# A change to a kernel

A Trainium2 kernel in raw Bass. Each change is traced through the code before it is run; then its result is given, and at the end why.

## The inputs

From the reference program:

~~~python
kernel_name = 'mk_conv_attn_hybrid_d2_conv_nhwc256_r2_33e697'
~~~

The reference program's inputs, by name, type and shape:

~~~text
x: float32 [4, 32, 32, 128]
L0_conv_W_up: float32 [512, 128]
L0_conv_conv_w: float32 [256, 1, 4]
L0_conv_conv_b: float32 [256]
L0_conv_Wq: float32 [64, 4, 4]
L0_conv_Wk: float32 [64, 4, 4]
L0_conv_Wv: float32 [64, 4, 4]
L0_conv_W_i: float32 [8, 768]
L0_conv_b_i: float32 [8]
L0_conv_W_f: float32 [8, 768]
L0_conv_b_f: float32 [8]
L0_conv_norm_w: float32 [256]
L0_conv_skip: float32 [256]
L0_conv_W_down: float32 [128, 256]
L1_attn_fc_w: float32 [128, 128]
L1_attn_fc_b: float32 [128]
L1_attn_score_w: float32 [128]
L1_ffn_Wr: float32 [128, 8]
L1_ffn_br: float32 [8]
L1_ffn_ln_g: float32 [8, 128]
L1_ffn_ln_b: float32 [8, 128]
L1_ffn_W1: float32 [8, 128, 512]
L1_ffn_b1: float32 [8, 512]
L1_ffn_W2: float32 [8, 512, 128]
L1_ffn_b2: float32 [8, 128]
~~~

## The kernel

This version passes the check below. Parts that the changes do not touch are left out, as marked.

~~~python
from contextlib import ExitStack
import concourse.bass as bass
from concourse import mybir
ALU = mybir.AluOpType
ACT = mybir.ActivationFunctionType
AX = mybir.AxisListType
F32 = mybir.dt.float32
BF16 = mybir.dt.bfloat16
I32 = mybir.dt.int32
U32 = mybir.dt.uint32
P = 128
B = 4
C = 128
S = 1024
T = S // P
N = B * P
TOK = B * S
INNER = 256
HALVES = INNER // P
NH = 8
DH = INNER // NH
HPH = NH // HALVES
DE = DH + 1
BH = B * NH
CONV = 4
E = 8
F = 512
FK = F // P
SUBS = 1
ROWS = SUBS * P
REGION = TOK + ROWS
XW = C + 2
MOE_TILES = 2 * TOK // ROWS + E
UNROLL = 8
OUTS = 4
# ... lines 36 to 41 stand in the diff
LN_EPS = 1e-5
ROW_EPS = 1e-6
def bc(ap, axis, n):
    shape = list(ap.shape)
    shape.insert(axis, n)
    return ap.unsqueeze(axis).broadcast_to(shape)
class Ring:
    FIRST = ["xm0", "xm1"]
    KV = ["k0", "v0", "k1", "v1", "k2", "v2", "k3", "v3"]
    STEP = [("score", -3), ("st0", 0), ("st1", 0), ("hnT", -2),
# ... lines 52 to 55 left out
            ("xm0", 3), ("xm1", 3), ("z0", 0), ("z1", 0), ("fc", -2), ("logit", -3)]
    def __init__(self, prologue):
        names = [(n, None) for n in prologue]
        names += [(n, t) for t in range(2) for n in self.FIRST]
# ... lines 60 to 70 stand in the diff
        return n % 2, n // 2
def block_kernel(nc, a, out):
    ctx = ExitStack()
    with ctx:
        def sb(name, shape, dt=F32):
            return ctx.enter_context(nc.sbuf_tensor(name, shape, dt))
# ... lines 77 to 79 left out
        def sem(name):
            if name not in sems:
                sems[name] = ctx.enter_context(nc.semaphore(name))
            return sems[name]
        xs = nc.dram_tensor("expert_rows", [E * REGION + ROWS, XW], F32).ap()
# ... lines 85 to 87 left out
        ident = sb("ident", [P, P])
        ident_b = sb("ident_b", [P, P], BF16)
        maskneg = sb("maskneg", [P, B, P], BF16)
        before = sb("before", [P, P], BF16)
# ... lines 92 to 98 left out
        mhalf = sb("mhalf", [P, N // P * 8])
        causal4 = sb("causal4", [P, B, B])
        region0 = sb("region0", [P, E])
        dest = sb("dest", [P, B, 2])
# ... lines 103 to 109 stand in the diff
        wqkv_n = sb("wqkv_n", [P, 3, HALVES, 4])
        bd = sb("bd", [P, HALVES, P])
# ... lines 112 to 134 left out
        gr = sb("gr", [C, B])
        xm2 = [sb(f"xm{i}", [P, HALVES, B, CONV - 1 + P]) for i in range(2)]
        cacc = sb("cacc", [P, HALVES, B, P])
# ... lines 138 to 140 left out
        qT2 = [sb(f"qT{i}", [P, HALVES, B, P]) for i in range(2)]
# ... lines 142 to 162 left out
        KVm = sb("KVm", [P, HALVES * B, HPH * DE])
# ... lines 164 to 166 left out
        dsq = sb("dsq", [P, 2, B, HPH, DH])
# ... lines 168 to 173 left out
        rs1 = sb("rs1", [P, B])
# ... lines 175 to 183 left out
        st3 = sb("st3", [P, B, 6])
        mv3 = sb("mv3", [P, B, 2])
        rs3 = sb("rs3", [P, B])
        v2 = sb("v2", [P, B])
        rs4 = sb("rs4", [P, B])
        xt = sb("xt", [P, B, C])
# ... lines 190 to 198 left out
        wk = sb("wk", [P, 2, B])
        wks = sb("wks", [P, B])
        tmpk = sb("tmpk", [P, 2, B, E])
        pos = sb("pos", [P, B, E])
        offs = sb("offs", [P, E])
# ... lines 204 to 228 stand in the diff
                {3: "p a b -> p (a b)", 4: "p a b c -> p (a b c)", 5: "p a b c d -> p (a b c d)"}[len(buf.shape)])
            n = 1
# ... lines 231 to 233 left out
            if len(shape) == 3:
                return v.rearrange("p (a b) -> p a b", a=shape[1])
# ... lines 236 to 241 stand in the diff
        wup_n = over(hn, 0, P, 4, C)
        wdn_n = over(hn, 4 * C, C, INNER)
        fcw_n = over(hn, 4 * C + INNER, C, C)
        bdT = over(osb, 0, P, 3, HALVES, P)
# ... lines 246 to 254 stand in the diff
        xeT = over(osb, 0, C, WBUFS, ROWS)
        w1f = [over(buf, F * i, C, F) for buf in (D, xact2[0]) for i in range(2)]
        ysum = over(qpT, 0, P, OUTS, SUBS, C)
        ya = [over(xT, 2 * B * C * i, P, 2 * B * C) for i in range(4)]
# ... lines 259 to 266 left out
        pO = [pb(f"pO{i}", [P, 512]) for i in range(2)]
# ... lines 268 to 271 left out
        def claim(eng, t, name):
            bank, n = use(t, name)
            if n > 0:
                eng.wait_ge(sem(f"general{bank}_read"), n)
            return pG[bank], sem(f"general{bank}_written")
        def arrived(eng, t, name):
            bank, n = use(t, name)
            eng.wait_ge(sem(f"general{bank}_written"), n + 1)
            return pG[bank], sem(f"general{bank}_read")
        def taken(eng, t, name):
            bank, n = use(t, name)
            eng.wait_ge(sem(f"general{bank}_read"), n + 1)
        def filled(eng, t, name):
            bank, n = use(t, name)
            eng.wait_ge(sem(f"general{bank}_written"), n + 1)
# ... lines 287 to 292 stand in the diff
        @block.sync
        def _(sp):
# ... lines 295 to 299 left out
            with nc.allow_non_contiguous_dma(reason="small weights, once"):
# ... lines 301 to 312 left out
                ] + [(bif[NH * b:NH * b + NH, k:k + 1], g(("L0_conv_b_i", "L0_conv_b_f")[k], "(h a) -> h a", a=1))
                     for b in range(B) for k in range(2)]:
                    sp.dma_start(dst, src).then_inc(sem("vectors_loaded"), 16)
            sp.dma_start(b2b[:, :, :], a["L1_ffn_b2"].unsqueeze(0).broadcast_to([P, E, C])).then_inc(sem("b2_loaded"), 16)
            sp.dma_start(w1[:, :, :], a["L1_ffn_W1"].rearrange("e d f -> d e f")).then_inc(sem("w1_loaded"), 16)
# ... lines 318 to 343 stand in the diff
            for u in range(UNROLL):
                sp.wait_ge(sem(f"y_sent{u}"), 16 * SUBS * ROUNDS)
            for t in range(T):
                sp.dma_start(ya[t], y2.rearrange("(t p kb) c -> t p kb c", kb=2 * B, p=P)[t]
                             ).then_inc(sem(f"y_loaded{t}"), 16)
        @block.scalar
        def _(act):
# ... lines 351 to 362 left out
            for i in range(8):
                bank, read = arrived(act, None, f"x{i}")
                nc.scalar.activation(xT[:, i // 2, 512 * (i % 2):512 * (i % 2) + 512], bank[:, :],
                                     ACT.Copy).then_inc(read, 1)
            bank, read = arrived(act, None, "wup")
            nc.scalar.activation(wupT[:, :, :].rearrange("p o c -> p (o c)"), bank[:, :], ACT.Copy).then_inc(read, 1)
            bank, read = arrived(act, None, "wdn")
            nc.scalar.activation(wdnT[:, :, :].rearrange("p o c -> p (o c)"), bank[:, 0:256],
                                 ACT.Copy).then_inc(read, 1)
            bank, read = arrived(act, None, "fcw")
            nc.scalar.activation(fcwT[:, :], bank[:, 0:C], ACT.Copy).then_inc(read, 1)
            def first_tap(t, f):
# ... lines 375 to 377 left out
                nc.scalar.activation(cacc[:, f], xm2[t % 2][:, f, :, 0:P], ACT.Identity, bias=vecs[:, 0, f:f + 1],
                                     scale=convw[:, f, 0:1]).then_inc(sem("tap0_done"), 1)
            def xm_copy(t, f):
# ... lines 381 to 383 left out
                nc.scalar.activation(xm2[t % 2][:, f, :, CONV - 1:], bank[:, :].rearrange("p (b i) -> p b i", b=B),
                                     ACT.Copy).then_inc(read, 1)
# ... lines 386 to 427 left out
            def q_copy(t):
                for f in range(HALVES):
                    bank, read = arrived(act, t, f"q{f}")
                    nc.scalar.activation(qT2[t % 2][:, f].rearrange("p b i -> p (b i)"), bank[:, :], ACT.Copy,
                                         scale=DH ** -0.5).then_inc(read, 1)
            def gate_exps(t):
# ... lines 434 to 441 left out
                nc.scalar.activation(gm2[:, 1, :], fmin[:, :], ACT.Exp, scale=-1.0).then_inc(sem("gm2_done"), 1)
            def gtok_copy(t):
                bank, read = arrived(act, t, "gtok")
                after(act, "norm_taken", 2 * (t - 1))
                nc.scalar.activation(gtok2[t % 2][:, 0].rearrange("p b h -> p (b h)"), bank[:, 0:BH],
                                     ACT.Copy).then_inc(sem("gscale_ready"), 1)
                nc.scalar.activation(gtok2[t % 2][:, 1].rearrange("p b h -> p (b h)"), bank[:, BH:2 * BH],
                                     ACT.Copy).then_inc(read, 1)
# ... lines 450 to 454 left out
            def out_copy(t, f):
                act.wait_ge(sem("half_ready"), 2 * t + f + 1)
                after(act, "hn_ready", 2 * (t - 1) + f + 1)
                for k in range(2):
                    nc.scalar.activation(osb[:, f, 2 * k:2 * k + 2].rearrange("p b h d -> p (b h d)"),
                                         pO[k][:, 0:2 * HPH * DE], ACT.Copy).then_inc(sem("half_copied"), 1)
            def square(t, f):
                act.wait_ge(sem("half_copied"), 4 * t + 2 * f + 2)
                nc.scalar.activation(dsq[:, f], osb[:, f, :, :, 0:DH], ACT.Square).then_inc(sem("dsq_done"), 1)
            def attn_rows(s):
                act.wait_ge(sem("bias1_made"), s + 1)
                for b in range(B):
                    nc.scalar.activation(hnm2[s % 2][:, b, :], x12[s % 2][:, b, :], ACT.Identity, bias=nb1[:, b:b + 1],
                                         scale=rs1[:, b:b + 1]).then_inc(sem("h1_ready"), 1)
            def route_rows(s):
                act.wait_ge(sem("bias3_made"), s + 1)
                after(act, "rows_scaled_out", B * s)
                for b in range(B):
                    nc.scalar.activation(xt[:, b, :], x_tok[:, b, s, :], ACT.Identity, bias=nb3[:, b:b + 1],
# ... lines 474 to 486 stand in the diff
                nc.scalar.activation(hnmT[:, :, :].rearrange("p b i -> p (b i)"), bank[:, :], ACT.Copy
                                     ).then_inc(read, 1)
            def attn_tanh(s):
                bank, read = arrived(act, s, "fc")
                nc.scalar.activation(qat[:, :, :].rearrange("p b i -> p (b i)"), bank[:, :], ACT.Tanh,
                                     bias=fcb[:, 0:1]).then_inc(read, 1)
            def attn_exp(s):
                act.wait_ge(sem("wat_ready"), s + 1)
                nc.scalar.activation(wat[:, :, :], wat[:, :, :], ACT.Exp).then_inc(sem("wat_exp"), 1)
            def rows_turned(s):
                bank, read = arrived(act, s, "tT")
                nc.scalar.activation(xtT[:, :, :].rearrange("p b i -> p (b i)"), bank[:, :], ACT.Copy
                                     ).then_inc(read, 1)
            def route_exp(s):
                act.wait_ge(sem("pex_ready"), s + 1)
                nc.scalar.activation(pex[:, :, :], pex[:, :, :], ACT.Exp).then_inc(sem("pex_exp"), 1)
# ... lines 503 to 521 left out
            def step(t):
# ... lines 523 to 585 left out
                if now or two:
                    nc.scalar.preload_act_table_set("natural_log_exp_and_others")
                if now:
                    square(t, 1)
# ... lines 590 to 597 stand in the diff
                if not (isinstance(r, int) and r == 0 and u < 2):
                    act.wait_ge(sem("result_ready"), i - 1)
# ... lines 600 to 615 left out
            act.wait_ge(sem("stored"), 16 * T)
        @block.tensor
        def _(pe):
            mm, tr = nc.tensor.matmul, nc.tensor.transpose
# ... lines 620 to 636 left out
            tr(bank[:, 0:C], fcw_n[:, :], ident[:, :]).then_inc(written, 1)
# ... lines 638 to 742 left out
                last.then_inc(sem("state_used"), 1)
# ... lines 744 to 750 left out
                    last.then_inc(sem("half_ready"), 1)
            def state(t, b):
                if b == 0:
                    pe.wait_ge(sem("vs_ready"), t + 1)
# ... lines 755 to 760 left out
            def attn_turn(s):
                bank, written = claim(pe, s, "hnT")
                pe.wait_ge(sem("h1_ready"), B * s + B)
                for b in range(B):
                    last = tr(bank[:, P * b:P * b + P], hnm2[s % 2][:, b, :], ident[:, :])
                last.then_inc(written, 1)
            def attn_fc(s):
                bank, written = claim(pe, s, "fc")
                taken(pe, s, "hnT")
                mm(bank[:, :], fcwT[:, :], hnmT[:, :, :].rearrange("p b i -> p (b i)"), start=True,
                   stop=True).then_inc(written, 1)
            def attn_score(s):
                bank, written = claim(pe, s, "score")
                taken(pe, s, "fc")
                for b in range(B):
                    last = mm(bank[:, b:b + 1], qat[:, b, :], scw[:, :], start=True, stop=True)
                last.then_inc(written, 1)
            def rows_turn(s):
                bank, written = claim(pe, s, "tT")
                pe.wait_ge(sem("xt_ready"), B * s + B)
                for b in range(B):
                    last = tr(bank[:, P * b:P * b + P], xt[:, b, :], ident[:, :])
                last.then_inc(written, 1)
            def logits(s):
                bank, written = claim(pe, s, "logit")
                taken(pe, s, "tT")
                for b in range(B):
                    last = mm(bank[:, E * b:E * b + E], xtT[:, b, :], wr[:, :], start=True, stop=True)
                last.then_inc(written, 1)
            def counts(s):
# ... lines 791 to 801 left out
            def turn_heads(s, f):
                bank, written = claim(pe, s, f"y{f}")
                pe.wait_ge(sem("hn_ready"), 2 * s + f + 1)
                for b in range(B):
                    last = tr(bank[:, P * b:P * b + P],
                              hn[:, b, HPH * f:HPH * f + HPH, :].rearrange("p h d -> p (h d)"), ident[:, :])
                last.then_inc(written, 1)
            def down(s):
# ... lines 810 to 819 left out
            pe.wait_ge(sem("pool_tables_made"), 1)
# ... lines 821 to 830 left out
            def step(t):
# ... lines 832 to 899 left out
                    up(t, 2, ("z0", "z1"))
                if two:
# ... lines 902 to 909 stand in the diff
                    pe.wait_ge(sem("inputs_ready"), UNROLL * r + u - 1)
                for j in range(SUBS):
                    last = tr(pG[u % 2][:, P * j:P * j + P], xin[u // 4][:, u % 4, j, 0:C], ident[:, :])
                last.then_inc(sem("rows_turned"), 1)
# ... lines 914 to 924 left out
            def result(r, u, e):
# ... lines 926 to 948 left out
            pe.wait_ge(sem("experts_packed"), 1)
            pe.wait_ge(sem("w2_loaded"), 16 * E)
            turn_in(0, 0)
            turn_in(0, 1)
            round_(0, True)
# ... lines 954 to 960 stand in the diff
            made = [0]
            def chain(ins):
                made[0] += 1
                ins.then_inc(sem("dve_chain"), 1)
                dve.wait_ge(sem("dve_chain"), made[0])
# ... lines 966 to 968 left out
            chain(v.memset(vext2[0][:, :, :, :], 1.0))
# ... lines 970 to 976 stand in the diff
                dve.wait_ge(sem(f"general{bank}_read"), n + 1)
# ... lines 978 to 984 left out
            for w in range(3):
                for f in range(HALVES):
                    v.tensor_tensor(bdT[:, w, f, :].rearrange("p (n d) -> p n d", d=4),
                                    block4[:, :].rearrange("p (n d) -> p n d", d=4),
                                    bc(wqkv_n[:, w, f, :], 1, 32), ALU.mult).then_inc(sem("bdT_made"), 1)
# ... lines 990 to 1004 left out
            v.tensor_scalar(gr[:, :], bank[:, 0:B], GN_EPS, None, ALU.add).then_inc(read, 1)
            dve.wait_ge(sem("gr_done"), 1)
# ... lines 1007 to 1100 left out
            def norm_a(t, f):
                o = osb[:, f]
                dve.wait_ge(sem("half_copied"), 4 * t + 2 * f + 2)
# ... lines 1104 to 1113 left out
            def norm_b(t, f):
                dve.wait_ge(sem("dsq_done"), 2 * t + f + 1)
                v.tensor_reduce(var[:, f], dsq[:, f], AX.X, ALU.add).then_inc(sem("norm_chain"), 1)
                dve.wait_ge(sem("norm_chain"), 4 * (2 * t + f) + 4)
                v.tensor_tensor(var[:, f], var[:, f], nsq[:, f], ALU.add).then_inc(sem("var_c"), 1)
            def norm2(t, f):
                dve.wait_ge(sem("rstd_ready"), 2 * t + f + 1)
                v.tensor_tensor(hn[:, :, HPH * f:HPH * f + HPH, :], osb[:, f, :, :, 0:DH], bc(var[:, f], 3, DH), ALU.mult
                                ).then_inc(sem("hn_ready"), 1)
            def gated(s, f):
# ... lines 1124 to 1131 left out
            def row(t, b):
                return x_tok[:, b, t, :]
            def residual(s):
                for k in range(2):
                    bank, read = arrived(dve, s, f"down{k}")
                    v.tensor_tensor(x12[s % 2][:, 2 * k:2 * k + 2, :], x_tok[:, 2 * k:2 * k + 2, s, :], bank[:, 0:2 * C].rearrange(
                        "p (b c) -> p b c", b=2), ALU.add).then_inc(read, 1)
            def residual_stats(s):
# ... lines 1140 to 1148 left out
                v.tensor_scalar(rs1[:, :], mv1[:, :, 1], LN_EPS, None, ALU.add).then_inc(sem("var1_ready"), 1)
            def attn_bias(s):
                dve.wait_ge(sem("rs1_ready"), s + 1)
                v.scalar_tensor_tensor(nb1[:, :], mv1[:, :, 0], -1.0, rs1[:, :], ALU.mult, ALU.mult
                                       ).then_inc(sem("bias1_made"), 1)
            def softmax_in(s):
# ... lines 1155 to 1164 left out
            def softmax_out(s):
# ... lines 1166 to 1173 left out
            def mix(s):
# ... lines 1175 to 1182 left out
            def mix_stats(s):
# ... lines 1184 to 1191 left out
                v.tensor_scalar(rs3[:, :], mv3[:, :, 1], LN_EPS, None, ALU.add).then_inc(sem("var3_ready"), 1)
            def route_bias(s):
                dve.wait_ge(sem("rs3_ready"), s + 1)
# ... lines 1195 to 1201 left out
            def route_logits(s):
                bank, read = arrived(dve, s, "logit")
                v.tensor_tensor(lg[:, :, :], bank[:, 0:B * E].rearrange("p (b e) -> p b e", b=B), bc(brb[:, :], 1, B),
                                ALU.add).then_inc(read, 1)
            def router(s):
                taken(dve, s, "logit")
                v.tensor_reduce(lmax[:, :], lg[:, :, :], AX.X, ALU.max).then_inc(sem("rank_chain"), 1)
                other = bc(lg[:, :, :], 2, E)
                own = bc(lg[:, :, :], 3, E)
                v.tensor_tensor(cmp[:, :, :, :], other, own, ALU.is_gt).then_inc(sem("rank_chain"), 1)
# ... lines 1212 to 1223 left out
                v.tensor_reduce(rank[:, :, :], cmp[:, :, :, :], AX.X, ALU.add).then_inc(sem("rank_chain"), 1)
                dve.wait_ge(sem("rank_chain"), 6 * s + 6)
                for k in range(2):
                    v.tensor_scalar(oh[:, k], rank[:, :, :], float(k), None, ALU.is_equal).then_inc(sem("oh_done"), 1)
                v.tensor_scalar(selb[:, :, :], rank[:, :, :], 1.5, None, ALU.is_lt).then_inc(sem("sel_ready"), 1)
            def places(s):
                bank, read = arrived(dve, s, "count")
                v.tensor_tensor(pos[:, :, :], bank[:, 0:B * E].rearrange("p (b e) -> p b e", b=B),
                                bc(offs[:, :], 1, B), ALU.add).then_inc(sem("route_chain"), 1)
                dve.wait_ge(sem("route_chain"), 7 * s + 1)
                v.tensor_tensor(offs[:, :], offs[:, :], bank[:, B * E:B * E + E], ALU.add).then_inc(read, 1)
            def places_out(s):
# ... lines 1236 to 1242 left out
                v.tensor_reduce(wk[:, :, :], tmpk[:, :, :, :], AX.X, ALU.add).then_inc(sem("route_chain"), 1)
                dve.wait_ge(sem("route_chain"), 7 * s + 3)
# ... lines 1245 to 1258 stand in the diff
                                oh[:, :, :, :].rearrange("p k b e -> p k (b e)"),
                                bc(pos[:, :, :].rearrange("p b e -> p (b e)"), 1, 2), ALU.mult
                                ).then_inc(sem("route_chain"), 1)
# ... lines 1262 to 1268 stand in the diff
            for f in range(HALVES):
                conv(0, f)
# ... lines 1271 to 1275 left out
            def step(t):
# ... lines 1277 to 1350 left out
                if one:
                    residual_stats(t - 1)
# ... lines 1353 to 1384 stand in the diff
                v.tensor_scalar(xeT[:, u % WBUFS, :], pG[u % 2][:, 0:ROWS], lngbT[:, bass.ds(e, 1)],
                                lngbT[:, bass.ds(e + E, 1)], ALU.mult, ALU.add).then_inc(sem("rows_scaled"), 1)
                v.tensor_copy(w1f[u % WBUFS][:, :], w1[:, bass.ds(e, 1), :].rearrange("p e f -> p (e f)")
# ... lines 1388 to 1390 left out
            def y_out(r, u, e):
                i = UNROLL * r + u
                dve.wait_ge(sem("result_ready"), i + 1)
                if not (isinstance(r, int) and r == 0 and u < OUTS):
                    dve.wait_ge(sem(f"y_sent{(u - OUTS) % UNROLL}"), 16 * SUBS * (r + (0 if u < OUTS else 1)))
# ... lines 1396 to 1403 left out
            def round_(r, more):
                behind = dve.value_load(doneby[0:1, bass.ds(r, 1)], min_val=0, max_val=E ** UNROLL - 1)
                packed = dve.value_load(ahead[0:1, bass.ds(r, 1)], min_val=0, max_val=E ** UNROLL - 1)
                for u in range(UNROLL):
                    e = (packed >> (EBITS * u)) & (E - 1)
                    if u + 2 < UNROLL:
                        inputs(r, u + 2, e)
                    elif more:
                        inputs(r + 1, u + 2 - UNROLL, e)
                    if u > 0:
# ... lines 1414 to 1438 stand in the diff
                                ).then_inc(sem("sum_a"), 1)
                dve.wait_ge(sem("sum_a"), t + 1)
# ... lines 1441 to 1443 left out
        def _(pool):
            g = nc.gpsimd
            made = [0]
            def chain(ins):
                made[0] += 1
                ins.then_inc(sem("pool_chain"), 1)
                pool.wait_ge(sem("pool_chain"), made[0])
            def select(ap, pattern, op, fill, base, cm):
                return g.affine_select(ap, ap, pattern, op, fill, base, cm)
            chain(g.memset(ident[:, :], 0.0))
            select(ident[:, :], [[1, P]], ALU.not_equal, 1.0, 0, -1).then_inc(sem("ident_made"), 1)
# ... lines 1455 to 1473 left out
            g.tensor_tensor(centre[:, :], centre[:, :], ident[:, :], ALU.add).then_inc(sem("centre_made"), 1)
# ... lines 1475 to 1490 left out
            chain(select(lower8[:, :, :], [[1, E], [-1, E]], ALU.is_ge, 0.0, -1, 0))
            chain(g.memset(causal4[:, :, :], 1.0))
            chain(select(causal4[:, :, :], [[1, B], [-1, B]], ALU.is_ge, 0.0, 0, 0))
            chain(g.iota(iota8[:, :], [[REGION, E]], 0, 0))
# ... lines 1495 to 1510 stand in the diff
                if t > 0:
                    filled(pool, t - 1, "st3")
                w = gtok2[t % 2][:, 0].rearrange("p b h -> p (b h)")
                g.tensor_tensor(vs[:, :, :, :].rearrange("p b h d -> p (b h) d"),
                                vext2[t % 2][:, :, :, :].rearrange("p b h d -> p (b h) d"), bc(w, 2, DE), ALU.mult
                                ).then_inc(sem("vs_ready"), 1)
# ... lines 1517 to 1522 left out
            def masked_state(t):
                taken(pool, t, "st3")
                pool.wait_ge(sem("state_used"), 2 * t + 2)
# ... lines 1526 to 1528 left out
            def rsqrt(ap, n, ready, count, done):
                pool.wait_ge(sem(ready), count)
                g.tensor_tensor(ap, ap, mhalf[:, 0:n], ALU.pow).then_inc(sem(done), 1)
            def scatter(s, choices):
                pool.wait_ge(sem("slots_ready"), s + 1)
                pool.wait_ge(sem("row_part"), 2 * (s + 1))
                pool.wait_ge(sem("rows_scaled_out"), B * (s + 1))
# ... lines 1536 to 1542 stand in the diff
                after(pool, "rows_scaled_out", B * s)
                g.tensor_tensor(rs4[:, :], v2[:, :], mhalf[:, 0:B], ALU.pow).then_inc(sem("rs4_ready"), 1)
            def head_rstd(t, f):
                rsqrt(var[:, f].rearrange("p b h -> p (b h)"), B * HPH, "var_c", 2 * t + f + 1, "rstd_ready")
            def step(t):
# ... lines 1548 to 1561 left out
                if four:
                    scatter(t - 4, (1,))
                if now:
                    skipped(t)
                if one:
# ... lines 1567 to 1574 stand in the diff
                    pool.sem_inc(sem("waits_apart"), 1)
                for j in range(SUBS):
                    g.indirect_dma_start(
                        y2, bass.IndirectOffsetOnAxis(xin[u // 4][:, u % 4, j, C + 1:C + 2].bitcast(U32), 0),
                        yout[:, u % OUTS, j, :], None, bounds_check=2 * TOK - 1, oob_is_err=False
                    ).then_inc(sem(f"y_sent{u}"), 16)
# ... lines 1581 to 1604 left out
~~~

## The check

Each version is built for the chip and then run in the instruction-level simulator with its race detector on. The run must end, and the outputs must be finite and agree with the reference within bounds. A version can fail by a data race, a semaphore race, a deadlock, NaN or inf, wrong values, a read of memory that it has not written, or a refusal by the build. The simulator fills memory that was never written with NaN and refuses most reads of bytes that still belong to an earlier tile. The race detector takes semaphore waits and drains, with what follows from them, as order. Queue order serves between TensorE's matmuls and transposes, except in the row-tile case below; on another engine it does not order a compute instruction's write after an earlier compute instruction's read, whatever the distance. It also counts as data races, when nothing orders them, two engines on one PSUM bank and 32-partition quadrant, reads included; two matmuls from different row tiles of one tiling mode into one bank and quadrant; and two Pool instructions in which different Q7 cores both read or both write the same 16 partitions, the cores being counted from each operand's start partition. A wait on an engine's compute instruction covers its earlier compute instructions. Most reads of SBUF or PSUM bytes last written under another tensor's name are refused, padding included.

## Change 1, to the kernel above

~~~diff
--- before.py
+++ after.py
@@ -36,6 +36,13 @@
 WBUFS = 4
 EBITS = 3
 ROUNDS = MOE_TILES // UNROLL
+SEEN = T - 2
+EARLY = 2
+assert UNROLL * EARLY <= 2 * B * (SEEN + 1) - E + 1
+PACKS = 2 * ROUNDS + 3
+DRAIN = [("score", 5), ("hnT", 6), ("count", 4), ("y0", 7), ("y1", 7), ("fc", 6), ("down0", 7), ("down1", 7),
+         ("score", 6), ("tT", 5), ("logit", 5), ("hnT", 7), ("fc", 7), ("score", 7), ("count", 5), ("tT", 6),
+         ("logit", 6), ("count", 6), ("tT", 7), ("logit", 7), ("count", 7)]
 SKIP = 1 << 20
 NEG = -1.0e30
 GN_EPS = 1e-5
@@ -60,11 +67,12 @@
         names += [(n, 0) for n in self.KV + ["gateT", "q0", "q1"]]
         names += [(n, 2) for n in self.FIRST]
         names += [(n, 0) for n in ("uq0", "uq1", "gtok")]
-        for t in range(T + 4):
+        for t in range(T):
             for n, lag in self.STEP:
                 if 0 <= t + lag < T and not (n in ("st0", "st1", "st2", "st3") and t == T - 1):
                     if (n, t + lag) not in names:
                         names.append((n, t + lag))
+        names += DRAIN
         self.place = {key: i for i, key in enumerate(names)}
     def use(self, t, name):
         n = self.place[(name, t)]
@@ -103,7 +111,10 @@
         tail = sb("tail", [P, XW])
         hsum = sb("hsum", [96, NH], BF16)
         iota8 = sb("iota8", [P, 8], I32)
-        iotat = sb("iotat", [1, MOE_TILES], I32)
+        iotap = sb("iotap", [P, 2], I32)
+        place = sb("place", [P, 2])
+        first = sb("first", [P, 1])
+        weave = sb("weave", [P, PACKS])
         wupT = sb("wupT", [C, 4, P])
         wdnT = sb("wdnT", [P, HALVES, C])
         fcwT = sb("fcwT", [C, C])
@@ -204,25 +215,21 @@
         slotf = sb("slotf", [P, 2, B])
         slot = sb("slot", [P, 2, B], I32)
         xrow = sb("xrow", [P, B, 2, XW])
-        cnt = sb("cnt", [1, E])
-        tls = sb("tls", [1, E])
-        tlsi = sb("tlsi", [1, E], I32)
-        tend = sb("tend", [1, E])
-        tbeg = sb("tbeg", [1, E])
-        eones = sb("eones", [1, E])
-        til = sb("til", [1, MOE_TILES])
-        tef = sb("tef", [1, MOE_TILES])
-        trf = sb("trf", [1, MOE_TILES])
+        tls = sb("tls", [P, E])
+        tlsi = sb("tlsi", [P, E], I32)
+        tend = sb("tend", [P, E])
+        tbeg = sb("tbeg", [P, E])
+        tdone = sb("tdone", [P, E])
+        eones = sb("eones", [P, E])
+        past = sb("past", [P, E])
+        ina = sb("ina", [P, E])
+        rowt = sb("rowt", [P, E])
+        passed = sb("passed", [P, 1])
+        expert = sb("expert", [P, 2])
+        beyond = sb("beyond", [P, 1])
+        start = sb("start", [P, 2])
         firstrow = sb("firstrow", [1, MOE_TILES], I32)
-        tex = sb("tex", [1, 1 + MOE_TILES + 2])
-        texi = sb("texi", [1, 3], I32)
-        ydig = sb("ydig", [1, ROUNDS, UNROLL])
-        doneff = sb("doneff", [1, ROUNDS])
-        doneby = sb("doneby", [1, ROUNDS], I32)
-        power = sb("power", [1, UNROLL])
-        digits = sb("digits", [1, ROUNDS, UNROLL])
-        aheadf = sb("aheadf", [1, ROUNDS])
-        ahead = sb("ahead", [1, ROUNDS], I32)
+        packs = sb("packs", [1, PACKS], I32)
         tailrow = sb("tailrow", [1, E], I32)
         def over(buf, lo, *shape):
             flat = buf[:] if len(buf.shape) == 2 else buf[:].rearrange(
@@ -236,6 +243,8 @@
             if len(shape) == 4:
                 return v.rearrange("p (a b c) -> p a b c", a=shape[1], b=shape[2])
             return v
+        def side(s):
+            return 1 if s in (T - 3, T - 1) else 0
         centre = over(hnm2[1], 0, P, P)
         block4 = over(hnm2[1], P, P, P)
         avg4 = over(hnm2[1], 2 * P, P, P)
@@ -246,9 +255,9 @@
         wg_n = over(dsq, 0, 2 * NH, 3 * INNER)
         lngb_n = over(dsq, 3 * INNER, 2 * E, C)
         b1n = over(xrow, 0, E, F)
-        past = over(qT2[0], 0, 1, MOE_TILES, E)
-        ina = over(dsq, 0, 1, MOE_TILES, E)
-        rowt = over(cacc, 0, 1, MOE_TILES, E)
+        xrows = [xrow, over(KVm, 0, P, B, 2, XW)]
+        slots = [slot, over(KVm, B * 2 * XW, P, 2, B).bitcast(I32)]
+        ahead, doneby, ends = packs[:, 0:ROUNDS], packs[:, ROUNDS:2 * ROUNDS], packs[:, 2 * ROUNDS:PACKS]
         xin = [over(vs, 0, P, 4, SUBS, XW), over(vext2[0], 0, P, 4, SUBS, XW)]
         hidT = [over(sz, 0, P, FK, ROWS), over(sx, 0, P, FK, ROWS)]
         yout = over(yT, 0, P, OUTS, SUBS, C)
@@ -287,6 +296,13 @@
         def after(eng, name, count):
             if count > 0:
                 eng.wait_ge(sem(name), count)
+        def row_free(eng, s):
+            if s == T - 3:
+                eng.wait_ge(sem("state_used"), 2 * T)
+            elif s > 0:
+                for k in range(2):
+                    for b in range(B):
+                        eng.wait_ge(sem(f"scattered{k}{b}"), 16 * (s - 1 if s > T - 3 else s))
         def g(src, pat=None, **kw):
             return a[src].rearrange(pat, **kw) if pat else a[src]
         block = ctx.enter_context(nc.Block())
@@ -318,26 +334,37 @@
             for e in range(E):
                 sp.dma_start(w2[:, e, :, :], a["L1_ffn_W2"][e].rearrange("(k p) d -> p k d", p=P)
                              ).then_inc(sem("w2_loaded"), 16)
+            def load(i, u):
+                row = sp.value_load(firstrow[0:1, bass.ds(i, 1)], min_val=0, max_val=E * REGION)
+                sp.dma_start(xin[u // 4][:, u % 4], xs[bass.ds(row, ROWS), :].rearrange("(j p) c -> p j c", p=P)
+                             ).then_inc(sem(f"rows_loaded{u}"), 16)
+            sp.wait_ge(sem("firsts_listed"), 1)
+            for k in range(2):
+                for b in range(B):
+                    sp.wait_ge(sem(f"scattered{k}{b}"), 16 * (SEEN + 1))
+            filled(sp, T - 2, "st3")
+            sp.wait_ge(sem("half_ready"), 2 * (T - 1))
+            sp.wait_ge(sem("vs_ready"), T - 1)
+            for u in range(UNROLL):
+                load(u, u)
             sp.wait_ge(sem("tails_known"), 1)
-            sp.wait_ge(sem("pool_tables_made"), 1)
+            sp.wait_ge(sem("tail_made"), 1)
             for e in range(E):
                 row = sp.value_load(tailrow[0:1, e:e + 1], min_val=0, max_val=E * REGION - ROWS)
                 sp.dma_start(xs[bass.ds(row, ROWS), :].rearrange("(j p) c -> p j c", p=P), bc(tail[:, :], 1, SUBS)
                              ).then_inc(sem("tails_written"), 16)
             sp.dma_start(xs[E * REGION:E * REGION + ROWS, :].rearrange("(j p) c -> p j c", p=P),
                          bc(tail[:, :], 1, SUBS)).then_inc(sem("tails_written"), 16)
+            for r in range(1, EARLY):
+                for u in range(UNROLL):
+                    sp.wait_ge(sem(f"y_sent{u}"), 16 * SUBS * r)
+                    load(r * UNROLL + u, u)
             sp.wait_ge(sem("tails_written"), 16 * (E + 1))
             for k in range(2):
                 for b in range(B):
                     sp.wait_ge(sem(f"scattered{k}{b}"), 16 * T)
-            sp.wait_ge(sem("table_made"), 1)
-            def load(i, u):
-                row = sp.value_load(firstrow[0:1, bass.ds(i, 1)], min_val=0, max_val=E * REGION)
-                sp.dma_start(xin[u // 4][:, u % 4], xs[bass.ds(row, ROWS), :].rearrange("(j p) c -> p j c", p=P)
-                             ).then_inc(sem(f"rows_loaded{u}"), 16)
-            for u in range(UNROLL):
-                load(u, u)
-            with sp.Fori(1, ROUNDS) as r:
+            sp.wait_ge(sem("rest_listed"), 1)
+            with sp.Fori(EARLY, ROUNDS) as r:
                 for u in range(UNROLL):
                     sp.wait_ge(sem(f"y_sent{u}"), 16 * SUBS * r)
                     load(r * UNROLL + u, u)
@@ -474,13 +501,10 @@
                                          scale=rs3[:, b:b + 1]).then_inc(sem("xt_ready"), 1)
             def send_rows(s):
                 act.wait_ge(sem("rs4_ready"), s + 1)
-                if s > 0:
-                    for k in range(2):
-                        for b in range(B):
-                            act.wait_ge(sem(f"scattered{k}{b}"), 16 * s)
+                row_free(act, s)
                 act.wait_ge(sem("xt_ready"), B * s + B)
                 for b in range(B):
-                    nc.scalar.activation(xrow[:, b, :, 0:C], bc(xt[:, b, :], 1, 2), ACT.Copy, scale=rs4[:, b:b + 1]
+                    nc.scalar.activation(xrows[side(s)][:, b, :, 0:C], bc(xt[:, b, :], 1, 2), ACT.Copy, scale=rs4[:, b:b + 1]
                                          ).then_inc(sem("rows_scaled_out"), 1)
             def attn_turned(s):
                 bank, read = arrived(act, s, "hnT")
@@ -590,8 +614,33 @@
                 if t + 3 < T:
                     for f in range(HALVES):
                         first_tap(t + 3, f)
-            for t in range(T + 4):
+            for t in range(T):
                 step(t)
+            nc.scalar.preload_act_table_set("exp_and_others")
+            attn_rows(6)
+            attn_exp(5)
+            attn_turned(6)
+            route_exp(4)
+            send_rows(4)
+            attn_tanh(6)
+            route_rows(5)
+            attn_exp(6)
+            rows_turned(5)
+            send_rows(5)
+            attn_rows(7)
+            attn_turned(7)
+            attn_tanh(7)
+            route_exp(5)
+            route_rows(6)
+            attn_exp(7)
+            rows_turned(6)
+            send_rows(6)
+            route_exp(6)
+            route_rows(7)
+            rows_turned(7)
+            send_rows(7)
+            route_exp(7)
+            nc.scalar.preload_act_table_set("gelu_and_others")
             def gelu(r, u):
                 i = UNROLL * r + u
                 act.wait_ge(sem("bias1_ready"), i + 1)
@@ -902,8 +951,40 @@
                     attn_fc(t - 2)
                 if three:
                     logits(t - 3)
-            for t in range(T + 4):
+            def list_firsts():
+                pe.wait_ge(sem("start_made"), 1)
+                pe.wait_ge(sem("half_copied"), 4 * T)
+                tr(pO[0][0:1, 0:P], start[:, 0:1], ident[:, :]).then_inc(sem("firsts_turned"), 1)
+            def list_rest():
+                pe.wait_ge(sem("start_made"), 2)
+                pe.wait_ge(sem("late_tables_made"), 1)
+                mm(pO[1][0:1, 0:PACKS], expert[:, 1:2], weave[:, :], start=True, stop=True
+                   ).then_inc(sem("experts_woven"), 1)
+                tr(pO[0][0:1, P:2 * P], start[:, 1:2], ident[:, :]).then_inc(sem("rest_turned"), 1)
+            for t in range(T):
                 step(t)
+            attn_score(5)
+            attn_turn(6)
+            counts(4)
+            turn_heads(7, 0)
+            turn_heads(7, 1)
+            attn_fc(6)
+            down(7)
+            attn_score(6)
+            rows_turn(5)
+            logits(5)
+            attn_turn(7)
+            attn_fc(7)
+            attn_score(7)
+            counts(5)
+            rows_turn(6)
+            logits(6)
+            counts(6)
+            list_firsts()
+            rows_turn(7)
+            logits(7)
+            counts(7)
+            list_rest()
             def turn_in(r, u):
                 pe.wait_ge(sem(f"rows_loaded{u}"), 16 * (r + 1))
                 if not (isinstance(r, int) and r == 0 and u < 2):
@@ -954,7 +1035,7 @@
             with pe.Fori(1, ROUNDS - 1) as r:
                 round_(r, True)
             round_(ROUNDS - 1, False)
-            result(ROUNDS - 1, UNROLL - 1, pe.value_load(texi[0:1, 2:3], min_val=0, max_val=E - 1))
+            result(ROUNDS - 1, UNROLL - 1, pe.value_load(ends[0:1, 2:3], min_val=0, max_val=E - 1))
         @block.vector
         def _(dve):
             v = nc.vector
@@ -970,7 +1051,6 @@
             chain(v.memset(vext2[1][:, :, :, :], 1.0))
             chain(v.memset(KV[:, :, :], 0.0))
             chain(v.memset(mhalf[:, :], -0.5))
-            chain(v.memset(eones[:, :], 1.0))
             v.memset(KVm[:, :, :], 0.0).then_inc(sem("state_ready"), 1)
             for i in range(8):
                 bank, n = use(None, f"x{i}")
@@ -1245,14 +1325,11 @@
                 v.tensor_tensor(wks[:, :], wk[:, 0, :], wk[:, 1, :], ALU.add).then_inc(sem("route_chain"), 1)
                 dve.wait_ge(sem("route_chain"), 7 * s + 4)
                 v.reciprocal(wks[:, :], wks[:, :]).then_inc(sem("route_chain"), 1)
-                if s > 0:
-                    for k in range(2):
-                        for b in range(B):
-                            dve.wait_ge(sem(f"scattered{k}{b}"), 16 * s)
+                row_free(dve, s)
                 dve.wait_ge(sem("route_chain"), 7 * s + 5)
-                v.tensor_tensor(xrow[:, :, :, C].rearrange("p b k -> p k b"), wk[:, :, :], bc(wks[:, :], 1, 2),
+                v.tensor_tensor(xrows[side(s)][:, :, :, C].rearrange("p b k -> p k b"), wk[:, :, :], bc(wks[:, :], 1, 2),
                                 ALU.mult).then_inc(sem("row_part"), 1)
-                v.tensor_copy(xrow[:, :, :, C + 1].bitcast(I32), dest[:, :, :]).then_inc(sem("row_part"), 1)
+                v.tensor_copy(xrows[side(s)][:, :, :, C + 1].bitcast(I32), dest[:, :, :]).then_inc(sem("row_part"), 1)
                 dve.wait_ge(sem("row_part"), 2 * s + 2)
                 v.tensor_scalar(dest[:, :, :], dest[:, :, :], float(2 * B * P), None, ALU.add)
                 v.tensor_tensor(tmpk[:, :, :, :].rearrange("p k b e -> p k (b e)"),
@@ -1262,7 +1339,7 @@
                 dve.wait_ge(sem("route_chain"), 7 * s + 6)
                 v.tensor_reduce(slotf[:, :, :], tmpk[:, :, :, :], AX.X, ALU.add).then_inc(sem("route_chain"), 1)
                 dve.wait_ge(sem("route_chain"), 7 * s + 7)
-                v.tensor_copy(slot[:, :, :], slotf[:, :, :]).then_inc(sem("slots_ready"), 1)
+                v.tensor_copy(slots[side(s)][:, :, :], slotf[:, :, :]).then_inc(sem("slots_ready"), 1)
             dve.wait_ge(sem("pool_tables_made"), 1)
             for f in range(HALVES):
                 halo(0, f)
@@ -1353,32 +1430,101 @@
                 if now:
                     norm_a(t, 0)
                     norm_b(t, 0)
-            for t in range(T + 4):
+            def tiles_left(part):
+                half = 0.5 - 0.5 / ROWS
+                mine = place[:, part:part + 1]
+                chain(v.tensor_tensor(tls[:, :], offs[:, :], region0[:, :], ALU.subtract))
+                chain(v.tensor_scalar(tls[:, :], tls[:, :], 1.0 / ROWS, half if part else -half, ALU.mult, ALU.add))
+                chain(v.tensor_copy(tlsi[:, :], tls[:, :]))
+                chain(v.tensor_copy(tls[:, :], tlsi[:, :]))
+                if part:
+                    chain(v.tensor_tensor(tls[:, :], tls[:, :], tdone[:, :], ALU.subtract))
+                chain(v.tensor_tensor_scan(tend[:, :], eones[:, :], tls[:, :], 0.0, ALU.mult, ALU.add))
+                chain(v.tensor_tensor(tbeg[:, :], tend[:, :], tls[:, :], ALU.subtract))
+                chain(v.tensor_scalar(past[:, :], tend[:, :], mine, None, ALU.is_le))
+                chain(v.tensor_scalar(ina[:, :], tbeg[:, :], mine, None, ALU.is_le))
+                chain(v.tensor_tensor(ina[:, :], ina[:, :], past[:, :], ALU.subtract))
+                if part:
+                    chain(v.tensor_tensor(tbeg[:, :], tbeg[:, :], tdone[:, :], ALU.subtract))
+                else:
+                    chain(v.tensor_scalar(tdone[:, :], tbeg[:, :], -1.0, float(UNROLL * EARLY), ALU.mult, ALU.add))
+                    chain(v.tensor_scalar(tdone[:, :], tdone[:, :], 0.0, None, ALU.max))
+                    chain(v.tensor_tensor(tdone[:, :], tdone[:, :], tls[:, :], ALU.min))
+                chain(v.tensor_scalar(rowt[:, :], tbeg[:, :], mine, -float(ROWS), ALU.subtract, ALU.mult))
+                chain(v.tensor_tensor(rowt[:, :], rowt[:, :], region0[:, :], ALU.add))
+                chain(v.tensor_tensor(rowt[:, :], rowt[:, :], ina[:, :], ALU.mult))
+                chain(v.tensor_reduce(passed[:, :], past[:, :], AX.X, ALU.add))
+                chain(v.tensor_scalar(beyond[:, :], passed[:, :], E - 0.5, float(E * REGION), ALU.is_gt, ALU.mult))
+                chain(v.tensor_reduce(start[:, part:part + 1], rowt[:, :], AX.X, ALU.add))
+                chain(v.tensor_scalar(expert[:, part:part + 1], passed[:, :], float(E - 1), None, ALU.min))
+                if part:
+                    chain(v.tensor_tensor(expert[:, 1:2], expert[:, 1:2], expert[:, 0:1], ALU.add))
+                else:
+                    chain(v.tensor_tensor(expert[:, 0:1], expert[:, 0:1], first[:, :], ALU.mult))
+                v.tensor_tensor(start[:, part:part + 1], start[:, part:part + 1], beyond[:, :], ALU.add
+                                ).then_inc(sem("start_made"), 1)
+            def list_firsts():
+                dve.wait_ge(sem("firsts_turned"), 1)
+                v.tensor_copy(firstrow[:, 0:UNROLL * EARLY], pO[0][0:1, 0:UNROLL * EARLY]
+                              ).then_inc(sem("firsts_listed"), 1)
+            def list_rest():
+                dve.wait_ge(sem("experts_woven"), 1)
+                v.tensor_copy(packs[:, :], pO[1][0:1, 0:PACKS]).then_inc(sem("experts_packed"), 1)
+                dve.wait_ge(sem("rest_turned"), 1)
+                v.tensor_copy(firstrow[:, UNROLL * EARLY:], pO[0][0:1, P + UNROLL * EARLY:P + MOE_TILES]
+                              ).then_inc(sem("rest_listed"), 1)
+            for t in range(T):
                 step(t)
+            attn_bias(6)
+            norm_a(7, 1)
+            norm_b(7, 1)
+            route_logits(4)
+            norm2(7, 0)
+            router(4)
+            norm2(7, 1)
+            softmax_in(5)
+            places(4)
+            places_out(4)
+            softmax_out(5)
+            gated(7, 0)
+            gated(7, 1)
+            mix(5)
+            mix_stats(5)
+            residual(7)
+            residual_stats(7)
+            route_bias(5)
+            softmax_in(6)
+            softmax_out(6)
+            attn_bias(7)
+            mix(6)
+            mix_stats(6)
+            route_logits(5)
+            router(5)
+            route_bias(6)
+            places(5)
+            places_out(5)
+            softmax_in(7)
+            softmax_out(7)
+            mix(7)
+            mix_stats(7)
+            route_logits(6)
+            router(6)
+            route_bias(7)
+            places(6)
+            places_out(6)
+            taken(dve, SEEN, "count")
+            dve.wait_ge(sem("late_tables_made"), 1)
+            tiles_left(0)
+            list_firsts()
+            route_logits(7)
+            router(7)
+            places(7)
             taken(dve, T - 1, "count")
-            chain(v.tensor_copy(tailrow[:, :], offs[0:1, :]))
-            v.tensor_tensor(cnt[:, :], offs[0:1, :], region0[0:1, :], ALU.subtract).then_inc(sem("tails_known"), 1)
-            dve.wait_ge(sem("tails_known"), 1)
-            chain(v.tensor_scalar(tls[:, :], cnt[:, :], 1.0 / ROWS, 0.5 - 0.5 / ROWS, ALU.mult, ALU.add))
-            chain(v.tensor_copy(tlsi[:, :], tls[:, :]))
-            chain(v.tensor_copy(tls[:, :], tlsi[:, :]))
-            chain(v.tensor_tensor_scan(tend[:, :], eones[:, :], tls[:, :], 0.0, ALU.mult, ALU.add))
-            chain(v.tensor_tensor(tbeg[:, :], tend[:, :], tls[:, :], ALU.subtract))
-            tile_i = bc(til[:, :], 2, E)
-            chain(v.tensor_tensor(past[:, :, :], bc(tend[:, :], 1, MOE_TILES), tile_i, ALU.is_le))
-            chain(v.tensor_reduce(tef[:, :], past[:, :, :], AX.X, ALU.add))
-            chain(v.tensor_scalar(tex[:, 1:1 + MOE_TILES], tef[:, :], float(E - 1), None, ALU.min))
-            chain(v.tensor_copy(texi[:, 0:2], tex[:, 1:3]))
-            chain(v.tensor_copy(texi[:, 2:3], tex[:, MOE_TILES:MOE_TILES + 1]))
-            chain(v.tensor_tensor(ina[:, :, :], bc(tbeg[:, :], 1, MOE_TILES), tile_i, ALU.is_le))
-            chain(v.tensor_tensor(ina[:, :, :], ina[:, :, :], past[:, :, :], ALU.subtract))
-            chain(v.tensor_tensor(rowt[:, :, :], tile_i, bc(tbeg[:, :], 1, MOE_TILES), ALU.subtract))
-            chain(v.tensor_scalar(rowt[:, :, :], rowt[:, :, :], float(ROWS), None, ALU.mult))
-            chain(v.tensor_tensor(rowt[:, :, :], rowt[:, :, :], bc(region0[0:1, :], 1, MOE_TILES), ALU.add))
-            chain(v.tensor_tensor(rowt[:, :, :], rowt[:, :, :], ina[:, :, :], ALU.mult))
-            chain(v.tensor_reduce(trf[:, :], rowt[:, :, :], AX.X, ALU.add))
-            chain(v.tensor_scalar(tef[:, :], tef[:, :], E - 0.5, float(E * REGION), ALU.is_gt, ALU.mult))
-            v.tensor_tensor(firstrow[:, :], trf[:, :], tef[:, :], ALU.add).then_inc(sem("table_made"), 1)
+            v.tensor_copy(tailrow[:, :], offs[0:1, :]).then_inc(sem("tails_known"), 1)
+            places_out(7)
+            dve.wait_ge(sem("start_made"), 1)
+            tiles_left(1)
+            list_rest()
             def inputs(r, u, e):
                 i = UNROLL * r + u
                 dve.wait_ge(sem("rows_turned"), i + 1)
@@ -1414,25 +1560,16 @@
                         y_out(r, u - 1, (behind >> (EBITS * u)) & (E - 1))
                     elif not (isinstance(r, int) and r == 0):
                         y_out(r - 1, UNROLL - 1, behind & (E - 1))
-            dve.wait_ge(sem("table_made"), 1)
-            shifted = tex[:, 3:3 + MOE_TILES].rearrange("p (r u) -> p r u", u=UNROLL)
-            chain(v.tensor_tensor(digits[:, :, :], shifted, bc(power[:, :], 1, ROUNDS), ALU.mult))
-            chain(v.tensor_reduce(aheadf[:, :], digits[:, :, :], AX.X, ALU.add))
-            chain(v.tensor_copy(ahead[:, :], aheadf[:, :]))
-            earlier = tex[:, 0:MOE_TILES].rearrange("p (r u) -> p r u", u=UNROLL)
-            chain(v.tensor_tensor(ydig[:, :, :], earlier, bc(power[:, :], 1, ROUNDS), ALU.mult))
-            chain(v.tensor_reduce(doneff[:, :], ydig[:, :, :], AX.X, ALU.add))
-            v.tensor_copy(doneby[:, :], doneff[:, :]).then_inc(sem("experts_packed"), 1)
             dve.wait_ge(sem("experts_packed"), 1)
             dve.wait_ge(sem("w1_loaded"), 16)
             dve.wait_ge(sem("b2_loaded"), 16)
             for u in range(2):
-                inputs(0, u, dve.value_load(texi[0:1, u:u + 1], min_val=0, max_val=E - 1))
+                inputs(0, u, dve.value_load(ends[0:1, u:u + 1], min_val=0, max_val=E - 1))
             round_(0, True)
             with dve.Fori(1, ROUNDS - 1) as r:
                 round_(r, True)
             round_(ROUNDS - 1, False)
-            y_out(ROUNDS - 1, UNROLL - 1, dve.value_load(texi[0:1, 2:3], min_val=0, max_val=E - 1))
+            y_out(ROUNDS - 1, UNROLL - 1, dve.value_load(ends[0:1, 2:3], min_val=0, max_val=E - 1))
             for t in range(T):
                 dve.wait_ge(sem(f"y_loaded{t}"), 16)
                 v.tensor_tensor(x_tok[:, :, t, :], x_tok[:, :, t, :], ya[t][:, 0:B], ALU.add
@@ -1495,16 +1632,24 @@
             chain(g.tensor_copy(region0[:, :], iota8[:, :]))
             chain(g.iota(iota8[:, :], [[1, B], [B, 2]], 0, 2 * B))
             chain(g.tensor_copy(dest[:, :, :].rearrange("p b k -> p (b k)"), iota8[:, :]))
-            chain(g.iota(iotat[:, :], [[1, MOE_TILES]], 0, 0))
-            chain(g.tensor_copy(til[:, :], iotat[:, :]))
-            for u in range(UNROLL):
-                chain(g.memset(power[:, u:u + 1], float(E ** u)))
-            chain(g.memset(tex[:, :], 0.0))
+            g.memset(hsum[0:1, 0:1], 0.0).then_inc(sem("pool_tables_made"), 1)
+            taken(pool, None, "gvar")
+            g.tensor_tensor(gr[:, :], gr[:, :], mhalf[:, 0:B], ALU.pow).then_inc(sem("gr_done"), 1)
             chain(g.memset(tail[:, :], 0.0))
             chain(g.iota(tail[:, C + 1:C + 2].bitcast(I32), [[0, 1]], SKIP, 0))
-            g.memset(tail[:, C:C + 1], 0.0).then_inc(sem("pool_tables_made"), 1)
-            taken(pool, None, "gvar")
-            g.tensor_tensor(gr[:, :], gr[:, :], mhalf[:, 0:B], ALU.pow).then_inc(sem("gr_done"), 1)
+            g.memset(tail[:, C:C + 1], 0.0).then_inc(sem("tail_made"), 1)
+            chain(g.iota(iotap[:, :], [[-UNROLL * EARLY, 2]], 0, 1))
+            chain(g.tensor_copy(place[:, :], iotap[:, :]))
+            chain(g.memset(first[:, :], 1.0))
+            chain(select(first[:, :], [[0, 1]], ALU.is_ge, 0.0, UNROLL * EARLY - 1, -1))
+            chain(g.memset(weave[:, :], 0.0))
+            for u in range(UNROLL):
+                chain(select(weave[:, 0:ROUNDS], [[-UNROLL, ROUNDS]], ALU.not_equal, float(E ** u), -2 - u, 1))
+                chain(select(weave[:, ROUNDS:2 * ROUNDS], [[-UNROLL, ROUNDS]], ALU.not_equal, float(E ** u), 1 - u, 1))
+            chain(select(weave[:, 2 * ROUNDS:2 * ROUNDS + 2], [[-1, 2]], ALU.not_equal, 1.0, 0, 1))
+            chain(g.memset(eones[:, :], 1.0))
+            select(weave[:, PACKS - 1:PACKS], [[0, 1]], ALU.not_equal, 1.0, 1 - MOE_TILES, 1
+                   ).then_inc(sem("late_tables_made"), 1)
             def values_scaled(t):
                 pool.wait_ge(sem("gscale_ready"), t + 1)
                 taken(pool, t, "v3")
@@ -1536,7 +1681,8 @@
                 for k in choices:
                     for b in range(B):
                         g.indirect_dma_start(
-                            xs, bass.IndirectOffsetOnAxis(slot[:, k, b:b + 1].bitcast(U32), 0), xrow[:, b, k, :], None
+                            xs, bass.IndirectOffsetOnAxis(slots[side(s)][:, k, b:b + 1].bitcast(U32), 0),
+                            xrows[side(s)][:, b, k, :], None
                         ).then_inc(sem(f"scattered{k}{b}"), 16)
             def row_scale(s):
                 pool.wait_ge(sem("v2_ready"), s + 1)
@@ -1567,8 +1713,22 @@
                     rsqrt(rs1[:, :], B, "var1_ready", t, "rs1_ready")
                 if now:
                     head_rstd(t, 0)
-            for t in range(T + 4):
+            for t in range(T):
                 step(t)
+            head_rstd(7, 1)
+            scatter(4, (0, 1))
+            rsqrt(rs3[:, :], B, "var3_ready", 6, "rs3_ready")
+            rsqrt(rs1[:, :], B, "var1_ready", 8, "rs1_ready")
+            row_scale(5)
+            rsqrt(rs3[:, :], B, "var3_ready", 7, "rs3_ready")
+            row_scale(6)
+            scatter(5, (0,))
+            rsqrt(rs3[:, :], B, "var3_ready", 8, "rs3_ready")
+            scatter(5, (1,))
+            scatter(6, (0,))
+            row_scale(7)
+            scatter(6, (1,))
+            scatter(7, (0, 1))
             def send(r, u):
                 pool.wait_ge(sem("y_weighted"), UNROLL * r + u + 1)
                 if not isinstance(r, int):
~~~

### Trace

1. Diff in order.
   - Constants: SEEN=6, EARLY=2, PACKS=21, and DRAIN with 21 ring names.
   - Ring: the step loop is cut to T=8, then DRAIN is appended.
   - Buffers: new iotap, place, first, weave [P,21], [P,E] tables, start, expert, packs; tex, til, texi and power are gone. `side(s)` is 1 for s=5,7. `xrows[1]` and `slots[1]` lie over KVm. `row_free` replaces the scattered waits.
   - SP: eight early loads, tails, eight more loads, then the loop from r=2.
   - ACT, PE, DVE and Pool: drains written out by hand. `list_firsts` and `list_rest` use pO[0] and pO[1].
   - DVE: `tiles_left(0/1)`, with packing replaced by a matmul.
   - Pool: tables moved later; scatters go through `xrows[side(s)]`.

2. Space in KVm. It has 8*132 = 1056 elements per partition. xrows[1] takes 4*2*130 = 1040 and slots[1] takes 8 from 1040, ending at 1048. It fits under one tensor name. The s=5 writes follow `state_used >= 16`, the last attention read of KVm. No later masked state is due, since the last st use is t=6.

3. Tables. place[p,0]=p and place[p,1]=p-16. `first` keeps 15-p>=0, so p<16. Part 0 with n rows rounds n/128-0.496: n=127 gives 0.496, so 0; n=128 gives 0.504, so 1. That is the floor. Full tiles number at least 49 after s=6, above the 16 used. tdone is clamp(16-tbeg, 0, tls). Part 1 takes the ceiling minus tdone, which is never negative, and its row is region0+128*(mine-tbeg+tdone). For p<16 in part 1, place is negative, so past=0 and expert=0; adding expert[:,0] restores the early expert.

4. weave. Ahead hits p=8r+u+2, behind p=8r+u-1, ends p=0,1,71. These match the old shifted and earlier slices. The largest pack is 8^8-1 = 2^24-1, exact in fp32. At r=8, u=6,7 the ahead digits read partitions 72 and 73, finite and unused, since the last round has `more` False.

5. New PSUM use. PE waits `half_copied >= 32`, every ACT read of pO (4 per t, 8 t). The second transpose into pO[0] follows `start_made >= 2`, which DVE reaches after its first pO[0] copy. The final pO[0] read precedes DVE `inputs`, which the expert matmuls need. Operands are [128,1] against [128,128] or [128,21], within one bank.

6. Is xin free at the early load? vs is last made for t=6 (`vs_ready >= 7`) and read by st (`filled(sp, T-2, "st3")`). vext2[0] is last used at t=6, covered by `half_ready >= 14` and the same vs_ready. These three waits close it for the printed users; `skipped` is not printed.

7. Are the early DRAM reads apart from scatter(7)? Part 0 lists only tiles filled through s=6, and later slots and tails lie above them. The rows are disjoint provided scatters 0..6 have landed, which rests on `sp.wait_ge(scattered{k}{b}, 112)`.

8. Drain order. The PE claims read score5, hnT6, count4, y0, y1, fc6, down0, down1, score6, tT5, logit5, hnT7, fc7, score7, count5, tT6, logit6, count6, tT7, logit7, count7: the DRAIN list exactly. Samples for a cycle:
   - count4 needs score5 read. DVE reaches `softmax_in(5)` before `places(4)`.
   - tT6 needs score7 read. DVE `softmax_in(7)` follows `places_out(5)`, whose exp comes from `route_exp(5)` after `attn_tanh(7)`.
   - `send_rows(7)` needs row_scale(7), which Pool issues after scatter(6,(0,)), and that needs only s=6 data.
   No cycle appears.

9. Who orders the scatters against each other? All scatters of one (k,b) add 16 to `scattered{k}{b}`. Before, the ACT and DVE waits `>= 16*s` preceded row s. So scatter(s) could be issued only after scatter(s-1) had landed: one DMA in flight per semaphore. The new `row_free` gives:
   - s=4: wait 64, scatters 0..3 done.
   - s=5: `state_used >= 16` only.
   - s=6: wait 80, meant as scatters 0..4.
   - s=7: wait 96, meant as scatters 0..5.

10. Can scatter(5) be issued while scatter(4) is in flight? Pool's waits in `scatter` are slots_ready 6, row_part 12 and rows_scaled_out 24. These come from DVE places_out(5) and ACT send_rows(5), whose row_free names no scattered semaphore. `row_scale(5)` waits rows_scaled_out 20, which shows the data was scaled and says nothing of a DMA landing. The intervening Pool rsqrts wait on DVE statistics. No printed line makes scatter(5) wait for scatter(4).

11. What does ACT's `scattered >= 80` then prove for s=6? Before scatter 4 the count is 64. With scatters 4 and 5 both in flight, 16 increments from any mix reach 80. The Trainium skill's page on DMA bandwidth and descriptors says exactly this: two DMAs in flight sharing a semaphore let early completions of the later one fill the earlier one's count. It also denies completion order on a queue, so Pool issue order closes nothing. scatter(5) does not depend on send_rows(6), so its increments are unordered with this wait.

12. The same recurs. At s=7, wait 96 can be met with scatter 6's increments: scatter(6,(0,)) is issued ahead of row_scale(7) and needs no completion of 5. SP's wait 112 can mix scatters 6 and 7, because send_rows(7) is gated only at the ambiguous 96. The SP wait protects the DRAM reads of step 7, so stale rows are possible downstream.

13. Does the splitting by k and b help? No. Each pair still has its own scatters 4 and 5 on one semaphore. Separate KVm storage removes the buffer conflict of 5 against 4 but not the counter's ambiguity. By contrast, y_loaded{t} has one semaphore per load, and w2_loaded is waited only at its full total.

14. Ranking. Arithmetic, space, PSUM order and ring order hold. The shared counter with two scatters in flight first matters at the s=6 wait of 80 on ACT and DVE, and is structural on every schedule. Data races on xrow or xs would be its consequence. The forecast is a semaphore race. The remaining doubt is whether the checker grants Pool-queue DMAs completion order in its model.

Verdict before the run: it fails with a semaphore race (chance of passing: 24 in 100).

### Result

The version failed with a semaphore race.

~~~text
SemaphoreRace: Activation (I-1770) waits for semaphore $113 scattered00 >= 80, which can be met by Pool (I-9152) (incremented it to 80) and also by Pool (I-9191) (incremented it to 96): on hardware the wait may pass after either.
~~~

## Trying a fix

Step 11 found it: Activation's `scattered00 >= 80`, met at 80 or 96 by Pool, is `row_free` at s=6 while scatters 4 and 5 share the counter. Step 12's waits share the slip. Scatters from `xrows[1]` need their own counter, with every wait recounted per buffer.

~~~diff
--- before.py
+++ after.py
@@ -300,4 +300,6 @@
             if s == T - 3:
                 eng.wait_ge(sem("state_used"), 2 * T)
+            elif s == T - 1:
+                eng.wait_ge(sem("side_scattered"), 16 * 2 * B)
             elif s > 0:
                 for k in range(2):
@@ -342,5 +344,6 @@
             for k in range(2):
                 for b in range(B):
-                    sp.wait_ge(sem(f"scattered{k}{b}"), 16 * (SEEN + 1))
+                    sp.wait_ge(sem(f"scattered{k}{b}"), 16 * SEEN)
+            sp.wait_ge(sem("side_scattered"), 16 * 2 * B)
             filled(sp, T - 2, "st3")
             sp.wait_ge(sem("half_ready"), 2 * (T - 1))
@@ -361,7 +364,5 @@
                     load(r * UNROLL + u, u)
             sp.wait_ge(sem("tails_written"), 16 * (E + 1))
-            for k in range(2):
-                for b in range(B):
-                    sp.wait_ge(sem(f"scattered{k}{b}"), 16 * T)
+            sp.wait_ge(sem("side_scattered"), 2 * 16 * 2 * B)
             sp.wait_ge(sem("rest_listed"), 1)
             with sp.Fori(EARLY, ROUNDS) as r:
@@ -1684,5 +1685,5 @@
                             xs, bass.IndirectOffsetOnAxis(slots[side(s)][:, k, b:b + 1].bitcast(U32), 0),
                             xrows[side(s)][:, b, k, :], None
-                        ).then_inc(sem(f"scattered{k}{b}"), 16)
+                        ).then_inc(sem("side_scattered" if side(s) else f"scattered{k}{b}"), 16)
             def row_scale(s):
                 pool.wait_ge(sem("v2_ready"), s + 1)
~~~

Scatters 0 to 4 and 6 count on `scattered{k}{b}`, each issued after the last landed. Scatter 5's eight DMAs bring `side_scattered` to 128; scatter 7 follows that wait and ends at 256. SP's waits of 96 and 128 then name whole sets. The patch adds one semaphore and no cyclic wait. What remains is a fault hidden behind the first, likeliest in the early loads over `vs` and `vext2[0]` or in left-out lines. Chance of passing: 77 in 100.

The patched version passed the check.

The run bears out the cause: with scatters 5 and 7 on `side_scattered`, the check passes (not run on a chip). The patch cures the fault, since each wait now counts whole sets. It keeps the overlap of scatters 4 and 5 and gives up no part of the change. No hunk was tested alone, so neither the s = 7 wait nor SP's recounts are proven apart from the Pool line.

## Why change 1 failed

The deciding rule comes from the message and from the Trainium skill's page on DMA bandwidth and descriptors: with two DMAs in flight on one semaphore, the later one's early completions can fill the earlier one's count. That page reports stale data from this on trn2.

In the old kernel, the wait of `16 * s` before every row after row 0 kept one DMA in flight per semaphore.

A chip can be harmed: row 6 could overwrite `xrow` while scatter(4) still reads it (not run).

The trace in hindsight. The forecast was right, and by the real cause; steps 9, 10 and 11 decide it and hold. Recounted: 1040 + 8 = 1048 of 1056 elements, 49 full tiles, packs at most 8^8 - 1, and the ring claims in the DRAIN order all hold.

The further waits of step 12 are mended in the patched version too: its first SP wait of 96 counts scatters 0 to 4 and 6, which are kept one at a time. The result settles step 14's doubt for this wait: the checker does not take the increments of scatters 4 and 5 on `scattered00` as ordered by the Pool queue. The patched version, with the same drain order, supports step 8 on deadlock. Step 6 rested partly on `skipped`, and step 2 on KVm uses, whose lines are left out.

To carry over. When a change double-buffers the source of DMAs and drops or lowers the wait that kept them one at a time, check each partial-count wait on their shared semaphore: a later DMA may fill the count unless it has its own semaphore, is ordered after that wait or after the increments it counts, or the wait is for the full total.
